# A change to a kernel

A Trainium2 kernel in raw Bass. Each change is traced through the code before it is run; then its result is given, and at the end why.

## The inputs

The reference program's inputs, by name, type and shape:

~~~text
x: float32 [16, 112, 256]
ctx_1024: float32 [16, 375, 256]
mask_BxS2_bf1: bool [16, 375]
mask_1x1xSxS2_ik1: int32 [1, 1, 112, 375]
g_xattn: float32 [4]
g_ffn: float32 [4]
L0_xattn_wq: float32 [256, 256]
L0_xattn_bq: float32 [256]
L0_xattn_wk: float32 [256, 256]
L0_xattn_bk: float32 [256]
L0_xattn_wv: float32 [256, 256]
L0_xattn_bv: float32 [256]
L0_xattn_ln_g: float32 [256]
L0_xattn_ln_b: float32 [256]
L0_xattn_kan_base_w: float32 [256, 256]
L0_xattn_kan_spline_w: float32 [256, 256, 8]
L0_xattn_kan_spline_scaler: float32 [256, 256]
L0_ffn_Wq: float32 [256, 256]
L0_ffn_routers: float32 [255, 256]
L0_ffn_leaf_keys: float32 [256, 256]
L0_ffn_leaf_values: float32 [256, 256]
L0_ffn_Wout_w: float32 [256, 256]
L0_ffn_Wout_b: float32 [256]
L1_xattn_Wq: float32 [1024, 256]
L1_xattn_Wkv: float32 [2048, 256]
L1_xattn_Wout: float32 [256, 1024]
L1_xattn_b_out: float32 [256]
L1_ffn_w1: float32 [8, 256, 128]
L1_ffn_b1: float32 [8, 128]
L1_ffn_w2: float32 [8, 128, 256]
L1_ffn_b2: float32 [8, 256]
L1_ffn_centroids: float32 [8, 256]
L1_ffn_w_route: float32 [8, 256]
L2_xattn_Wq: float32 [256, 256]
L2_xattn_bq: float32 [256]
L2_xattn_Wk: float32 [256, 256]
L2_xattn_bk: float32 [256]
L2_xattn_Wv: float32 [256, 256]
L2_xattn_bv: float32 [256]
L2_xattn_Wo: float32 [256, 256]
L2_xattn_bo: float32 [256]
L2_ffn_ln_w: float32 [256]
L2_ffn_Wg: float32 [256, 8]
L2_ffn_bg: float32 [8]
L2_ffn_W1a: float32 [8, 256, 1024]
L2_ffn_b1a: float32 [8, 1024]
L2_ffn_W1b: float32 [8, 256, 1024]
L2_ffn_b1b: float32 [8, 1024]
L2_ffn_W2: float32 [8, 1024, 256]
L2_ffn_b2: float32 [8, 256]
L3_xattn_Wq: float32 [256, 256]
L3_xattn_bq: float32 [256]
L3_xattn_Wk: float32 [256, 256]
L3_xattn_bk: float32 [256]
L3_xattn_Wv: float32 [256, 256]
L3_xattn_bv: float32 [256]
L3_xattn_Wo: float32 [256, 256]
L3_xattn_bo: float32 [256]
L3_ffn_w1: float32 [8, 704, 256]
L3_ffn_w2: float32 [8, 256, 704]
L3_ffn_w3: float32 [8, 704, 256]
L3_ffn_new_w1: float32 [1, 704, 256]
L3_ffn_new_w2: float32 [1, 256, 704]
L3_ffn_new_w3: float32 [1, 704, 256]
L3_ffn_gate_weight: float32 [8, 256]
L3_ffn_new_gate_weight: float32 [1, 256]
L3_ffn_gate_bias: float32 [1]
~~~

## The kernel

This version passes the check below. Parts that the changes do not touch are left out, as marked.

~~~python
from contextlib import ExitStack
import numpy as np
import concourse.bass as bass
from concourse import mybir
F32 = mybir.dt.float32
U8 = mybir.dt.uint8
I32 = mybir.dt.int32
ALU = mybir.AluOpType
ACT = mybir.ActivationFunctionType
AX = mybir.AxisListType
P = 128
B, S, D, SK = 16, 112, 256, 375
DC = D // P
KC = 3
KT = SK // KC
EPS = 1e-5
# ... lines 17 to 19 left out
        self.sem, self.per = new(name), per
    def at(self, b, k=0):
        return b * self.per + (k + 1)
def has(b, lag):
    return not isinstance(b, int) or b - lag >= 0
def more(b):
    return not isinstance(b, int) or b < B - 1
def exists(b):
    return not isinstance(b, int) or 0 <= b < B
# ... lines 29 to 38 left out
class Core:
# ... lines 40 to 63 left out
    def inverse_root(self, pool, t):
        return pool.tensor_tensor(t[:], t[:], self.minus_half[:].unsqueeze(1).to_broadcast([S, B, 1]), ALU.pow)
# ... lines 66 to 70 left out
        for dst, src, sem in self.requested:
# ... lines 72 to 74 left out
        for sem in self.spent_sems:
            pool.sem_clear(sem)
class Arena:
    def __init__(self, core, name, width):
        self.room, self.used = core.stack.enter_context(core.nc.sbuf_tensor(name, [P, width], F32)), 0
# ... lines 80 to 82 left out
    def take(self, shape):
        rows, *dims = shape
        begin, self.used = self.used, self.used + int(np.prod(dims))
        part = self.room[0:rows, begin:self.used]
        letters = "abc"[:len(dims)]
        if len(dims) == 1:
            return part
        return part.rearrange(f"p ({' '.join(letters)}) -> p {' '.join(letters)}", **dict(zip(letters, dims)))
class Norm:
    def __init__(self, core, sb, sig):
        self.core = core
        self.mv, self.rstd = sb("mv", [S, B, 2]), sb("rstd", [S, B, 1])
        self.s_mv, self.s_var = sig("ln_mv", 1), sig("ln_var", 1)
        self.ready = sig("rstd_ready", 1).sem
    def on_vector(self, dve):
        for b in range(B):
            dve.bn_aggr(self.mv[:, b, :], self.core.row_stats[:, b, :]).then_inc(self.s_mv.sem, 1)
        dve.wait_ge(self.s_mv.sem, B)
        dve.tensor_scalar(self.rstd[:], self.mv[:, :, 1:2], EPS, None, ALU.add).then_inc(self.s_var.sem, 1)
    def on_gpsimd(self, pool):
        pool.wait_ge(self.s_var.sem, 1)
        self.core.inverse_root(pool, self.rstd).then_inc(self.ready, 1)
def sub_names(ctx, nc, stage):
    sb = lambda n, s, d=F32: ctx.enter_context(nc.sbuf_tensor(f"{stage}_{n}", s, d))
    ps = lambda n, s, d=F32: ctx.enter_context(nc.psum_tensor(f"{stage}_{n}", s, d))
    return sb, ps
SKP = SK + 1
def batches(eng, body, lead, tail):
    body(-1, 1)
    for b in range(lead):
        body(b, b % 2)
    with eng.Fori(lead // 2, B // 2 - 1, 1) as j:
        body(j * 2, 0)
        body(j * 2 + 1, 1)
    for b in range(B - 2, B + tail):
# ... lines 118 to 124 stand in the diff
        [[], [("q", 4), ("k", 4)], [("k", 5), ("k", 6)], [("k", 7)]]],
    2: [[[], [("k", 0)], [("kr", 0)], [("xT",)]],
        [[], [("q", 0)], [("out",)], [("qr", 0)]],
        [[], [("v", 0, 0)], [("v", 1, 0)], [("v", 2, 0)]],
        [[], [("k", 1)], [("kr", 1)], [("rt",)]]],
    3: [[[], [("k", 0)], [("v", 0, 0)], [("xT",)]],
        [[], [("out",)], [("q", 0)], []],
        [[], [("v", 1, 0)], [], []],
        [[], [("k", 1)], [("v", 2, 0)], [("rt",)]]],
}
BANKS, TURNS = 3, 3
# ... lines 136 to 142 stand in the diff
def attention_stage(core, layer, heads, hd, scale, rope=False, mask=None, kan=False, moe=None):
    nc, dram = core.nc, core.dram
    x_all, ident, gate = core.x_all, core.ident, core.gates[:, layer:layer + 1]
    tag = f"a{layer}"
    DQ = heads * hd
    QC = DQ // P
    name = lambda n: f"L{layer}x_{n}"
    GH = 4
    NG = heads // GH
    WIDE = P // max(hd, 32)
    late = layer != 1
    divided = late and not kan
    cycles = CYCLES[layer]
    lead, tail = (4, 2) if kan else (2, 1)
    ring, places = [], 0
    for i in range(NG):
        for pos in range(TURNS + 1):
            for u in ([("turn", i, pos - 1)] if pos else []) + cycles[i][pos]:
                if u[0] != "rest":
                    ring.append((u, places % BANKS))
                places += 1
    assert places % BANKS == 0
    bank_of = dict(ring)
    jobs = [u for u, _ in ring if LAG[u[0]] == 1]
    index_of = {j: i for i, j in enumerate(jobs)}
    plain = lambda u: u[0] in ("k", "kr", "v", "xT", "qtok") or (u[0] == "q" and layer == 1)
    on_bank = {r: [j for j in jobs if plain(j) and bank_of[j] == r] for r in range(BANKS)}
# ... lines 170 to 174 left out
    OC = heads * hd // P
    o_parts = 2 if hd == 64 else 1
    o_blocks = OC // o_parts
    with ExitStack() as ctx:
# ... lines 179 to 195 left out
        if hd == 16:
            halves = room([P, 2])
            small += [(halves, "halves")]
        if kan:
# ... lines 200 to 216 left out
        for part, signal in ((small, s_small), (weights, s_w)):
            for dst, what in part:
                src = dram[name(what)]
                if what in ("bqrow", "bvrow", "bo"):
                    src = src.to_broadcast([S, D])
# ... lines 222 to 224 left out
        if kan:
# ... lines 226 to 233 left out
        qT = sb("qT", [P, 2, 2 if hd == 16 else 1, QC, S])
        kT = sb("kT", [P, 2, QC, SK])
        VW = max(hd, 32)
        v = sb("v", [KT, 2, KC, heads, VW])
        probs = sb("probs", [S, 2, GH, SKP])
        pT = sb("pT", [KT, 2, GH * KC, S])
        negmax = sb("negmax", [S, heads])
        rowsum = sb("rowsum", [S, 2, heads])
        rinv = sb("rinv", [S, heads])
        oT = sb("oT", [P, OC, S])
        if divided:
            rexp = sb("rexp", [S, heads, hd])
# ... lines 246 to 250 left out
        if hd == 16:
# ... lines 252 to 260 left out
        if kan:
            qtok = sb("qtok", [S, 2, D])
            res = sb("res", [S, D])
            stats2, mv2, rstd2 = sb("stats2", [S, 6]), sb("mv2", [S, 2]), sb("rstd2", [S, 1])
# ... lines 265 to 268 left out
            dist = sb("dist", [P, DC, 8, S])
            near2, near1 = sb("near2", [P, DC, 8, S]), sb("near1", [P, DC, 8, S])
# ... lines 271 to 273 left out
        full_ps = ps("full_ps", [P, BANKS, 512])
# ... lines 275 to 280 left out
        s_scores = sig("scores_ready", heads)
        s_max = sig("max_ready", heads if mask else heads // 2)
        s_probs = sig("probs_ready", heads)
# ... lines 284 to 287 left out
        s_scaled = sig("probs_scaled", heads)
# ... lines 289 to 301 left out
        if hd == 16:
# ... lines 303 to 306 left out
        if kan:
            s_setup = sig("setup", 1)
            s_k1, s_k2 = sig("kan_dve_early", KAN_EARLY), sig("kan_dve_late", KAN_LATE)
            s_ka1, s_ka2 = sig("kan_act_early", KAN_ACTS_EARLY), sig("kan_act_late", KAN_ACTS_LATE)
            s_kp = sig("kan_pool", KAN_POOLS)
            s_pow2 = sig("rstd2_ready", 1)
            s_oback = sig("o_turned", 1)
# ... lines 314 to 316 left out
        def copied(u, b):
            kind = u[0]
            if plain(u):
                r = bank_of[u]
# ... lines 321 to 333 left out
            if kind == "oback":
                return s_k1.sem, s_k1.at(b, KAN_RES - 1)
            if kind == "lnt":
                return s_k1.sem, s_k1.at(b, KAN_LNT)
            return s_x.sem, s_x.at(b)
        def ahead(t, par, i):
            if i + 1 < NG:
                return [(t, par, i + 1)] if exists(t) else []
            return [(t + 1, 1 - par, 0)] if exists(t + 1) else []
# ... lines 343 to 346 left out
        def head(i, a):
            return 8 * (i // 2) + 2 * a + i % 2 if hd == 16 else i * GH + a
        def uses_at(t, i, pos):
            return [u for u in cycles[i][pos] if u[0] != "rest" and exists(t + LAG[u[0]])]
        def v_of(par, t, part):
            if hd == 16:
                pairs = v[:, par, t].rearrange("p h w -> p (h w)").rearrange("p (j a d) -> p j a d", a=4, d=16)
                return pairs[:, :, 0::3, :]
            h = v_width // hd
            return v[:, par, t, part * h:(part + 1) * h, 0:hd]
        def v_job(job_ps):
            if hd == 16:
                return job_ps[0:KT, 0:v_width].rearrange("p (j e d) -> p j e d", e=2, d=16)
            return job_ps[0:KT, 0:v_width].rearrange("p (h d) -> p h d", d=hd)
        def q_of(par, n):
            if hd == 16:
                r = 32 * ((n % 8) // 2)
                return qT[r:r + 32, par, n % 2, n // 8, :], r, 32, n // 8
            at = n * hd
            return qT[at % P:at % P + hd, par, 0, at // P, :], at % P, hd, at // P
        with nc.Block() as block:
            @block.sync
            def _(sp):
                if mask == "scores":
                    sp.dma_start(mask_in[:, 0, :], dram["mask_scores"]).then_inc(s_maskin[0].sem, 16)
                def load(b, par, known):
# ... lines 373 to 376 left out
                    if mask == "keys":
# ... lines 378 to 380 left out
                        sp.dma_start(mask_in[:, par, :], dram["mask_keys"][b].to_broadcast([S, SK])).then_inc(s_maskin[par].sem, 16)
# ... lines 382 to 390 left out
            def _(pool):
# ... lines 392 to 404 left out
                def spread(b):
                    pool.wait_ge(s_rinv.sem, s_rinv.at(b))
                    pool.sem_inc(s_tick[3].sem, 1)
                    pool.tensor_copy(rexp[:], rinv[:].unsqueeze(2).to_broadcast([S, heads, hd])).then_inc(s_rexp.sem, 1)
                def kan_early(b):
                    pool.wait_ge(s_k1.sem, s_k1.at(b, KAN_VAR))
                    pool.tensor_tensor(rstd2[:], rstd2[:], core.minus_half[:], ALU.pow).then_inc(s_pow2.sem, 1)
                def square(b, c):
                    pool.wait_ge(s_ka2.sem, s_ka2.at(b, KAN_NEAR2[c]))
                    pool.sem_inc(s_tick[3].sem, 1)
                    pool.tensor_tensor(sq2[:, c], near2[:, c], near2[:, c], ALU.mult).then_inc(s_kp.sem, 1)
                def cube(b, c):
                    pool.wait_ge(s_kp.sem, s_kp.at(b, KAN_SQ2[c]))
                    pool.sem_inc(s_tick[3].sem, 1)
                    pool.tensor_tensor(near2[:, c], sq2[:, c], near2[:, c], ALU.mult).then_inc(s_kp.sem, 1)
                def add_bases(b, c):
                    pool.wait_ge(s_k2.sem, s_k2.at(b, KAN_CUBE1[c]))
                    pool.wait_ge(s_kp.sem, s_kp.at(b, KAN_CUBE2[c]))
                    if has(b, 1):
                        pool.wait_ge(s_out.sem, s_out.at(b - 1))
                    pool.sem_inc(s_tick[3].sem, 1)
                    pool.tensor_tensor(bases[:, c], near2[:, c], near1[:, c], ALU.add).then_inc(s_kp.sem, 1)
                def kan_body(t, par):
                    if exists(t - 2):
# ... lines 429 to 438 stand in the diff
                def body(t, par):
                    if exists(t + 1):
                        power(t + 1)
                    if rope and exists(t + 1):
                        rope_add(t + 1, 1 - par, 0)
                    if exists(t + 1):
                        if isinstance(t, int) and t == -1:
                            pool.wait_ge(s_bo.sem, 3 if late else 1)
                        add_bias(t + 1)
                    if divided and exists(t):
                        spread(t)
                    if rope and exists(t + 1):
                        rope_add(t + 1, 1 - par, 1)
                if kan:
                    power(0)
                batches(pool, kan_body if kan else body, lead, tail)
            @block.tensor
            def _(pe):
                pe.wait_ge(s_w.sem, 16 * len(weights))
                pe.wait_ge(s_small.sem, 16 * len(small))
                def bank_free(u, t):
                    k = ring.index((u, bank_of[u]))
                    for back in range(1, len(ring) + 1):
                        before, bank = ring[(k - back) % len(ring)]
                        b = t + LAG[before[0]] - (back > k)
                        if bank == bank_of[u] and exists(b):
                            pe.wait_ge(*copied(before, b))
                            break
                def run_use(u, t, par):
                    kind, b = u[0], t + LAG[u[0]]
                    par = par if LAG[kind] % 2 == 0 else 1 - par
                    use_ps = full_ps[:, bank_of[u], :]
# ... lines 471 to 479 left out
                    elif kind == "v":
                        if u == kv[0]:
                            in_ctx(pe, b, par)
                        _, k, part = u
                        for c in range(DC):
                            mm = pe.matmul(use_ps[0:KT, 0:v_width], ctxT[:, par, c, k * KT:(k + 1) * KT],
                                           wv[:, c, part * v_width:(part + 1) * v_width],
# ... lines 487 to 504 left out
                    elif kind == "qtok":
# ... lines 506 to 520 left out
                    elif kind == "oback":
# ... lines 522 to 524 left out
                        mm.then_inc(s_oback.sem, 1)
                    elif kind == "lnt":
                        pe.wait_ge(s_k1.sem, s_k1.at(b, KAN_RESN))
# ... lines 528 to 532 left out
                def kan_output(b, kan_ps):
                    if isinstance(b, int) and b == 0:
                        pe.wait_ge(s_setup.sem, 4 + DC)
                    pe.wait_ge(s_k2.sem, s_k2.at(b, KAN_SILU))
                    for c in range(DC):
                        pe.matmul(kan_ps, silu[:, c, :], base_w[:, c, :], start=(c == 0), stop=False)
                    for c in range(DC):
                        pe.wait_ge(s_kp.sem, s_kp.at(b, KAN_BASES[c]))
# ... lines 541 to 544 left out
                def scores(b, par, i):
# ... lines 546 to 550 left out
                    else:
                        needed = [("k", chunk), ("k", chunk + 1), ("q", chunk // 4 * 4)]
                        last_on = {bank_of[u]: u for u in sorted(needed, key=index_of.get)}
                        for u in last_on.values():
                            pe.wait_ge(*copied(u, b))
                    if i == 0:
                        if hd == 16:
# ... lines 558 to 569 left out
                def turn(b, i, k):
# ... lines 571 to 577 left out
                    for j in used:
                        a, t = divmod(j, KC)
                        mm = pe.transpose(full_ps[0:KT, bank_of["turn", i, k], (j % 4) * S:(j % 4 + 1) * S],
                                          probs[:, i % 2, a, t * KT:(t + 1) * KT], ident[0:S, 0:S])
                    mm.then_inc(s_turned.sem, 1)
                def pv(b, par, i):
# ... lines 584 to 591 left out
                    first, last = (i % 2 == 0, i % 2 == 1) if hd == 16 else (True, True)
                    for a0 in range(0, GH, WIDE):
                        block = i // 2 if hd == 16 else (i * GH + a0) // WIDE % 4
# ... lines 595 to 600 left out
                def body(t, par):
                    for i in range(NG):
                        for group in ahead(t, par, i):
                            scores(*group)
                        for group in behind(t, par, i):
                            pv(*group)
# ... lines 607 to 611 left out
                if hd == 16:
# ... lines 613 to 620 left out
            def _(act):
                act.wait_ge(s_small.sem, 16 * len(small))
                def copy_use(u, t, par):
# ... lines 624 to 627 left out
                    use_ps = full_ps[:, bank_of[u], :]
# ... lines 629 to 641 left out
                    elif kind == "v":
                        _, k, part = u
                        if hd == 16 and isinstance(b, int) and b < 2:
                            act.wait_ge(s_zero.sem, 1)
                        act.activation(v_of(par, k, part), v_job(use_ps), ACT.Copy).then_inc(free, 1)
                    elif kind == "xT":
                        if has(b, 1):
                            act.wait_ge(*job([j for j in jobs if j[0] in ("q", "qr", "qtok")][-1], b - 1))
# ... lines 650 to 655 left out
                    elif hd == 16:
# ... lines 657 to 665 left out
                def exps(b, par, i, which):
                    for a in which:
                        n, m = head(i, a), i * GH + a
                        act.wait_ge(s_max.sem, s_max.at(b, m if mask else m // 2))
                        src = masked[:, i % 2, a, :] if mask else sc_ps[:, a, 0:SK]
                        act.activation(probs[:, i % 2, a, 0:SK], src, ACT.Exp, bias=negmax[:, m:m + 1],
                                       scale=-1.0 if mask else 1.0,
                                       accum_out=rowsum[:, par, n:n + 1]).then_inc(s_probs.sem, 1)
                def copy_turn(b, i):
                    act.wait_ge(s_turned.sem, s_turned.at(b, TURNS * i))
                    act.activation(pT[:, i % 2, 0:4, :], full_ps[0:KT, bank_of["turn", i, 0], 0:4 * S]
                                   .rearrange("p (j s) -> p j s", j=4), ACT.Copy).then_inc(s_pTc[0].sem, 1)
                def copy_o(b, part):
                    act.wait_ge(s_pv.sem, s_pv.at(b, (part + 1) * NG // o_parts - 1))
                    if has(b, 1):
                        used = s_oback if kan else s_out
                        act.wait_ge(used.sem, used.at(b - 1))
                    act.activation(oT[:, part * o_blocks:(part + 1) * o_blocks, :],
                                   o_ps[:, 0:o_blocks * S].rearrange("p (c s) -> p c s", c=o_blocks),
                                   ACT.Copy).then_inc(s_o.sem, 1)
                def near(b, c, dst, reach):
                    act.wait_ge(s_ka1.sem, s_ka1.at(b, KAN_ABS[c]))
                    act.activation(dst[:, c], dist[:, c], ACT.Relu, scale=-1.0, bias=reach).then_inc(s_ka2.sem, 1)
                def near_two(b, c):
                    if has(b, 1):
                        act.wait_ge(s_kp.sem, s_kp.at(b - 1, KAN_BASES[c]))
                    near(b, c, near2, 2.0)
# ... lines 693 to 738 stand in the diff
                        groups = ahead(t, par, i)
                        for group in groups:
                            exps(*group, (0, 1))
                        if exists(t):
                            copy_turn(t, i)
                        for group in groups:
                            exps(*group, (2, 3))
                        if i == 0 and not divided and exists(t - 1):
                            copy_o(t - 1, o_parts - 1)
                        if o_parts == 2 and i == NG // 2 and exists(t):
                            copy_o(t, 0)
                        for pos in range(1, TURNS + 1):
                            copies(t, par, i, pos)
                if kan:
                    act.wait_ge(s_setup.sem, 2)
                batches(act, kan_body if kan else body, lead, tail)
            @block.vector
            def _(dve):
                dve.wait_ge(s_small.sem, 16 * len(small))
                def hold(sem, value):
                    dve.wait_ge(sem, value)
                    dve.sem_inc(s_tick[1].sem, 1)
                if hd == 16:
                    dve.memset(v[:], 0.0).then_inc(s_zero.sem, 1)
                if mask == "scores":
# ... lines 764 to 767 left out
                if kan:
                    dve.tensor_tensor(bqrow[:], bqrow[:], bvrow[:], ALU.add).then_inc(s_setup.sem, 1)
                    dve.tensor_scalar(bqs[:], bq[:], scale, None, ALU.mult).then_inc(s_setup.sem, 1)
                elif divided:
                    dve.tensor_copy(bvb[:], bv[:].unsqueeze(2).to_broadcast([P, OC, S])).then_inc(s_bo.sem, 1)
# ... lines 773 to 780 left out
                def norm_stats(b):
                    dve.bn_stats(stats[:], x_all[:, b, :]).then_inc(s_ln.sem, 1)
                    hold(s_ln.sem, s_ln.at(b, 0))
                    dve.bn_aggr(mv[:], stats[:]).then_inc(s_ln.sem, 1)
                    dve.wait_ge(s_ln.sem, s_ln.at(b, 1))
                    dve.tensor_scalar(rstd[:], mv[:, 1:2], EPS, None, ALU.add).then_inc(s_ln.sem, 1)
# ... lines 787 to 792 left out
                def make_mask(b, par):
                    in_ctx(dve, b, par, s_maskin)
                    if has(b, 2):
                        dve.wait_ge(s_max.sem, s_max.at(b - 2, heads - 1))
                    dve.tensor_scalar(mask_add[:, par, :], mask_in[:, par, :], 1.0, FLT_MAX, ALU.subtract, ALU.mult)\
                        .then_inc(s_mask.sem, 1)
                def copy_use(u, t, par):
                    if on_scalar(u) or u[0] in ("oback", "lnt"):
# ... lines 801 to 803 left out
                    use_ps = full_ps[:, bank_of[u], :]
                    free = copied(u, b)[0]
                    if kind == "out":
                        update(b, use_ps)
                        return
                    if kind == "kan":
# ... lines 810 to 826 left out
                    elif kind == "v":
                        _, k, part = u
                        dve.tensor_copy(v_of(par, k, part), v_job(use_ps)).then_inc(free, 1)
                    else:
                        dve.tensor_tensor(qtok[:, par, :], use_ps[0:S, 0:D], bqrow[:], ALU.add).then_inc(free, 1)
                def halve_q(b, par):
# ... lines 833 to 840 left out
                    if has(b, 2):
                        dve.wait_ge(s_scores.sem, s_scores.at(b - 2, heads - 1))
# ... lines 843 to 845 left out
                def row_max(b, par, i):
                    if mask == "keys" and i == 0:
                        dve.wait_ge(s_mask.sem, s_mask.at(b))
                    for a in range(GH) if mask else range(GH // 2):
                        m = i * GH + a
                        if mask:
                            hold(s_scores.sem, s_scores.at(b, m))
                            bias = mask_add[:, par if mask == "keys" else 0, :]
                            dve.tensor_tensor_reduce(out=masked[:, i % 2, a, :], in0=sc_ps[:, a, 0:SK], in1=bias,
                                                     scale=-1.0, scalar=FLT_MAX, op0=ALU.add, op1=ALU.min,
                                                     accum_out=negmax[:, m:m + 1]).then_inc(s_max.sem, 1)
                        else:
                            m = i * GH + 2 * a
                            dve.wait_ge(s_scores.sem, s_scores.at(b, m + 1))
                            dve.tensor_reduce(negmax[:, m:m + 2], sc_ps[:, 2 * a:2 * a + 2, 0:SK], AX.X, ALU.max,
                                              negate=True).then_inc(s_max.sem, 1)
                def invert(b, par):
                    dve.wait_ge(s_probs.sem, s_probs.at(b, heads - 1))
                    dve.reciprocal(rinv[:], rowsum[:, par, :]).then_inc(s_rinv.sem, 1)
                def scale_probs(b, par, i):
                    m = i * GH
                    dve.wait_ge(s_probs.sem, s_probs.at(b, m + GH - 1))
                    dve.reciprocal(rinv[:, m:m + GH], rowsum[:, par, m:m + GH]).then_inc(s_rinv.sem, 1)
                    hold(s_rinv.sem, s_rinv.at(b, i))
                    for a in range(GH):
                        dve.tensor_scalar(probs[:, i % 2, a, :], probs[:, i % 2, a, :], rinv[:, m + a:m + a + 1], None,
                                          ALU.mult).then_inc(s_scaled.sem, 1)
                def copy_turn(b, i, k):
                    dve.wait_ge(s_turned.sem, s_turned.at(b, TURNS * i + k))
                    dve.tensor_copy(pT[:, i % 2, 4 * k:4 * (k + 1), :], full_ps[0:KT, bank_of["turn", i, k], 0:4 * S]
                                    .rearrange("p (j s) -> p j s", j=4)).then_inc(s_pTc[1].sem, 1)
                def divide_o(b):
                    dve.wait_ge(s_pv.sem, s_pv.at(b, NG - 1))
                    dve.wait_ge(s_rtc.sem, s_rtc.at(b))
                    if has(b, 1):
                        dve.wait_ge(s_out.sem, s_out.at(b - 1))
                    dve.tensor_tensor(oT[:], o_ps[:, 0:OC * S].rearrange("p (c s) -> p c s", c=OC), rt[:], ALU.mult)\
                        .then_inc(s_o.sem, 1)
                def update(b, use_ps):
                    dve.wait_ge(s_out.sem, s_out.at(b))
                    if not kan:
                        dve.wait_ge(s_biased.sem, s_biased.at(b))
                    dve.scalar_tensor_tensor(out=x_all[:, b, :], in0=use_ps[0:S, 0:D], scalar=gate,
                                             in1=x_all[:, b, :], op0=ALU.mult, op1=ALU.add).then_inc(s_x.sem, 1)
# ... lines 890 to 909 stand in the diff
                            .then_inc(s_k1.sem, 1)
                    if part == 2:
                        dve.wait_ge(s_lnt.sem, s_lnt.at(b))
                        ln_ps = full_ps[:, bank_of[("lnt",)], :]
                        for c in range(DC):
                            dve.tensor_scalar(lnT[:, c, :], ln_ps[:, c * S:(c + 1) * S], lng[:, c:c + 1],
                                              lnb[:, c:c + 1], ALU.mult, ALU.add).then_inc(s_k1.sem, 1)
                        dve.wait_ge(s_k1.sem, s_k1.at(b, KAN_LNT))
                        if has(b, 1):
                            dve.wait_ge(s_ka2.sem, s_ka2.at(b - 1, KAN_NEAR1[1]))
                        for c in range(DC):
                            distance(c)
                def distance(c):
                    dve.scalar_tensor_tensor(
                        out=dist[:, c], in0=lnT[:, c, :].unsqueeze(1).to_broadcast([P, 8, S]), scalar=2.5,
                        in1=centers[:].unsqueeze(2).to_broadcast([P, 8, S]),
                        op0=ALU.mult, op1=ALU.subtract).then_inc(s_k1.sem, 1)
                def kan_silu(b):
                    if has(b, 1):
                        dve.wait_ge(s_out.sem, s_out.at(b - 1))
                    dve.wait_ge(s_ka1.sem, s_ka1.at(b, KAN_TANH))
                    dve.scalar_tensor_tensor(out=silu[:], in0=bend[:], scalar=1.0, in1=lnT[:], op0=ALU.add,
                                             op1=ALU.mult).then_inc(s_k2.sem, 1)
                def kan_cube(b, c):
                    dve.wait_ge(s_ka2.sem, s_ka2.at(b, KAN_SQ1[c]))
                    dve.scalar_tensor_tensor(out=near1[:, c], in0=sq1[:, c], scalar=-4.0,
                                             in1=near1[:, c], op0=ALU.mult, op1=ALU.mult).then_inc(s_k2.sem, 1)
                def copies(t, par, i, pos):
                    for u in uses_at(t, i, pos):
                        copy_use(u, t, par)
                def kan_body(t, par):
                    if isinstance(t, int) and t == 0:
# ... lines 942 to 976 stand in the diff
                    if exists(t - 2):
                        row_stats(t - 2)
                def body(t, par):
                    for i in range(NG):
                        groups = ahead(t, par, i)
                        for group in groups:
                            row_max(*group)
                        if i == 0 and divided and exists(t - 1):
                            divide_o(t - 1)
                        if divided and i == NG - 1 and exists(t):
                            invert(t, par)
                        if hd == 16 and i == 2 and exists(t + 1):
                            halve_q(t + 1, 1 - par)
                        if i == 0 and exists(t + 1):
                            if moe and isinstance(t, int) and t + 1 < lead:
                                dve.wait_ge(moe.x_in, 16 * (t + 2))
                            norm_stats(t + 1)
                        copies(t, par, i, 1)
                        if exists(t):
                            copy_turn(t, i, 1)
                        if i == 0 and exists(t + 1):
                            norm_apply(t + 1)
                            if mask == "keys":
                                make_mask(t + 1, 1 - par)
                        copies(t, par, i, 2)
                        if exists(t):
                            copy_turn(t, i, 2)
                        copies(t, par, i, 3)
                        if not late:
                            for group in groups:
                                scale_probs(*group)
                        if i == NG - 1 and exists(t - 1):
                            row_stats(t - 1)
                def kan_setup():
# ... lines 1011 to 1014 left out
                    for c in range(DC):
                        dve.tensor_tensor(spline_w[:, c], spline_w[:, c],
                                          scaler[:, c, :].unsqueeze(1).to_broadcast([P, 8, D]),
                                          ALU.mult).then_inc(s_setup.sem, 1)
                if kan:
                    norm_stats(0)
                    norm_apply(0)
                batches(dve, kan_body if kan else body, lead, tail)
def setup_stage(core):
    nc = core.nc
    core.x_rest_in = core.lasting("x_rest_in")
# ... lines 1026 to 1028 left out
    with nc.Block() as block:
        @block.sync
        def _(sp):
            sp.dma_start(core.gates[:], core.dram["gates"].to_broadcast([S, 8])).then_inc(s_g, 16)
# ... lines 1033 to 1048 left out
def tree_stage(core):
# ... lines 1050 to 1054 left out
    with ExitStack() as ctx:
# ... lines 1056 to 1086 left out
        with nc.Block() as block:
# ... lines 1088 to 1173 left out
            def _(dve):
# ... lines 1175 to 1181 left out
                def tree(g):
# ... lines 1183 to 1185 left out
                    for level in range(LEVELS):
# ... lines 1187 to 1194 left out
                        else:
                            ins = dve.tensor_tensor(below, paths[level - 1][:].unsqueeze(3)
                                                    .to_broadcast([S, 2, n, 2]), here, ALU.mult)
# ... lines 1198 to 1219 left out
class Plan:
# ... lines 1221 to 1225 left out
    def __init__(self, core, ctx, layer, E):
# ... lines 1227 to 1230 left out
        self.part = sb("part", [P, T])
# ... lines 1232 to 1234 left out
def route_stage(core, layer, E, moe):
# ... lines 1236 to 1241 left out
    with ExitStack() as ctx:
# ... lines 1243 to 1249 left out
        else:
# ... lines 1251 to 1256 left out
            loads += [(bg[:], dram[name("gate_bias")]), (number[:], dram[f"numbers{E}"].to_broadcast([S, E])),
                      (below[:], dram["below"]), (limits[:], dram["limits"].to_broadcast([S, LIMITS])),
                      (before[:], dram[f"before{E}"].to_broadcast([S, E * E])),
                      (tile_no[:], dram[f"tile_no{E}"]), (slot_no[:], dram["slot_no"].to_broadcast([S, P])),
                      (first_no[:], dram[f"first_no{E}"].to_broadcast([S, T])),
# ... lines 1262 to 1288 left out
            at, place = sb("at", [S, B, 8], mybir.dt.uint32), sb("place", [S, B, 8])
# ... lines 1290 to 1319 left out
        with nc.Block() as block:
# ... lines 1321 to 1441 left out
            def _(dve):
# ... lines 1443 to 1496 left out
                def done(ins):
                    steps[0] += 1
                    ins.then_inc(s_rt.sem, 1)
                    dve.wait_ge(s_rt.sem, steps[0])
                over_experts = lambda t: t.unsqueeze(2).to_broadcast([S, B, E])
# ... lines 1502 to 1523 left out
                else:
# ... lines 1525 to 1528 left out
                    every = number[:].unsqueeze(1).to_broadcast([S, B, E])
# ... lines 1530 to 1556 left out
                    counts = now[:, 2 * B - 1, :].unsqueeze(2).to_broadcast([S, E, LIMITS])
                    done(dve.tensor_tensor(over[:], counts, limits[:].unsqueeze(1).to_broadcast([S, E, LIMITS]),
                                           ALU.is_gt))
                    done(dve.tensor_reduce(tiles_of[:], over[:], AX.X, ALU.add))
                    done(dve.tensor_tensor(earlier[:], before[:], tiles_of[:].unsqueeze(1).to_broadcast([S, E, E]),
# ... lines 1562 to 1564 left out
                    done(dve.tensor_tensor(passed[:], tile_no[:].unsqueeze(2).to_broadcast([1, T, E]),
                                           ends[0:1].unsqueeze(1).to_broadcast([1, T, E]), ALU.is_ge))
# ... lines 1567 to 1572 left out
                    done(dve.tensor_tensor(new[:], new[:], first[:].unsqueeze(1).to_broadcast([S, 2 * B, E]), ALU.add))
# ... lines 1574 to 1579 left out
                    by_tile = lambda t: t.unsqueeze(2).to_broadcast([S, 2 * B, T])
                    done(dve.tensor_tensor(in_tile[:, :, 0, :], first_no[:].unsqueeze(1).to_broadcast([S, 2 * B, T]),
                                           by_tile(high[:]), ALU.is_equal))
                    for k in range(2):
                        dve.tensor_tensor(in_tile[:, k * B:(k + 1) * B, 1, :], in_tile[:, k * B:(k + 1) * B, 0, :],
                                          token[:].unsqueeze(2).to_broadcast([S, B, T]), ALU.mult)
                    done(dve.tensor_tensor(in_tile[:, :, 2, :], in_tile[:, :, 0, :],
                                           by_tile(share[:].rearrange("s k b -> s (k b)")), ALU.mult))
                    for c in range(0, 2 * B, SPOTS):
                        dve.tensor_tensor(at_slot[:, c:c + SPOTS, :],
                                          slot_no[:].unsqueeze(1).to_broadcast([S, SPOTS, P]),
                                          low[:, c:c + SPOTS].unsqueeze(2).to_broadcast([S, SPOTS, P]),
# ... lines 1592 to 1595 left out
                    dve.tensor_copy(plan.part[:], part_ps)
# ... lines 1597 to 1602 left out
def small_experts_stage(core, moe):
    nc, dram, x_all = core.nc, core.dram, core.x_all
    E = 8
    with ExitStack() as ctx:
# ... lines 1607 to 1621 left out
        with nc.Block() as block:
# ... lines 1623 to 1628 left out
            def groups(eng, body):
# ... lines 1630 to 1633 left out
            def _(pe):
# ... lines 1635 to 1654 left out
                groups(pe, body)
            @block.scalar
            def _(act):
# ... lines 1658 to 1665 left out
                groups(act, body)
            @block.vector
            def _(dve):
# ... lines 1669 to 1678 left out
                groups(dve, body)
    moe.stack.close()
def experts_stage(core, layer, E, F, moe, out=None):
# ... lines 1682 to 1694 left out
    with ExitStack() as ctx:
# ... lines 1696 to 1734 left out
        with nc.Block() as block:
# ... lines 1736 to 1760 left out
            def _(sp):
                if biased:
                    sp.dma_start(ln_w[:], dram[name("ln_w")]).then_inc(s_ln.sem, 16)
                def load(t, par):
# ... lines 1765 to 1775 left out
                    if biased:
                        sp.dma_start(b2[:, par], dram[name("b2")][bass.ds(e, 1), :].to_broadcast([P, D]))\
# ... lines 1778 to 1829 left out
            def _(act):
# ... lines 1831 to 1838 left out
                def body(t, par):
# ... lines 1840 to 1850 left out
                    if biased:
# ... lines 1852 to 1854 left out
                        act.activation(b2_part[:, par, :], b2[:, par, :], ACT.Copy, scale=plan.part[:, bass.ds(t, 1)])\
# ... lines 1856 to 1862 left out
            def _(dve):
                def body(t, par):
# ... lines 1865 to 1879 left out
                    part = plan.part[:, bass.ds(t, 1)]
                    if biased:
                        dve.wait_ge(s_b2.sem, s_b2.at(t))
                        dve.scalar_tensor_tensor(out=y_out[:, par, :], in0=y_ps[:, par, 0:D], scalar=part,
                                                 in1=b2_part[:, par, :], op0=ALU.mult, op1=ALU.add)\
                            .then_inc(s_y.sem, 1)
                    else:
                        dve.tensor_scalar(y_out[:, par, :], y_ps[:, par, 0:D], part, None, ALU.mult)\
# ... lines 1888 to 1893 left out
def flamingo(nc, dram, out):
    with ExitStack() as stack:
        core = Core(nc, dram, stack)
        moe = [None] + [Moe() for _ in range(3)]
        todo = [
            attention_stage(core, 0, heads=8, hd=32, scale=D ** -0.5, kan=True),
            tree_stage(core),
            attention_stage(core, 1, heads=16, hd=64, scale=64 ** -0.5, mask="keys"),
            route_stage(core, 1, 8, moe[1]),
            small_experts_stage(core, moe[1]),
            attention_stage(core, 2, heads=16, hd=16, scale=0.25, rope=True),
            route_stage(core, 2, 8, moe[2]),
            experts_stage(core, 2, 8, 1024, moe[2]),
            attention_stage(core, 3, heads=16, hd=16, scale=0.25, mask="scores", moe=moe[2]),
# ... lines 1908 to 2008 left out
~~~

## The check

Each version is built for the chip and then run in the instruction-level simulator with its race detector on. The run must end, and the outputs must be finite and agree with the reference within bounds. A version can fail by a data race, a semaphore race, a deadlock, NaN or inf, wrong values, a read of memory that it has not written, or a refusal by the build. The simulator fills memory that was never written with NaN and refuses most reads of bytes that still belong to an earlier tile.

## Change 1, to the kernel above

~~~diff
--- before.py
+++ after.py
@@ -118,7 +118,7 @@
         body(b, b % 2)
 CYCLES = {
     0: [[[("xT",)], [("k", 0)], [("q", 0), ("oback",)], [("v", 0, 0), ("k", 1)]],
-        [[], [("lnt",)], [("kan",)], [("v", 1, 0), ("qtok",), ("v", 2, 0), ("rest",)]]],
+        [[], [], [("lnt",), ("kan",)], [("v", 1, 0), ("qtok",), ("v", 2, 0), ("rest",)]]],
     1: [[[], [("v", 0, 0), ("v", 0, 1)], [("v", 1, 0)], [("v", 1, 1)]],
         [[], [("v", 2, 0), ("v", 2, 1)], [("out",)], [("xT",)]],
         [[], [("k", 0), ("q", 0)], [("k", 1), ("k", 2)], [("k", 3)]],
@@ -136,7 +136,7 @@
 LAG = {"k": 1, "kr": 1, "v": 1, "xT": 1, "q": 1, "qr": 1, "qtok": 1, "rt": 0, "turn": 0, "out": -1,
        "oback": -1, "lnt": -1, "kan": -2}
 KAN_RES, KAN_VAR, KAN_RESN, KAN_LNT, KAN_DIST, KAN_EARLY = 1, 4, 5, 7, (8, 9), 10
-KAN_SILU, KAN_CUBE1, KAN_LATE = 0, (1, 2), 3
+KAN_SILU, KAN_CUBE1, KAN_LATE = 2, (0, 1), 3
 KAN_TANH, KAN_ABS, KAN_ACTS_EARLY = 0, (1, 2), 3
 KAN_NEAR2, KAN_NEAR1, KAN_SQ1, KAN_ACTS_LATE = (0, 1), (2, 4), (3, 5), 6
 KAN_SQ2, KAN_CUBE2, KAN_BASES, KAN_POOLS = (0, 2), (1, 3), (4, 5), 6
@@ -429,10 +429,11 @@
                         for c in range(DC):
                             square(t - 2, c)
                             cube(t - 2, c)
+                    if exists(t - 2):
+                        add_bases(t - 2, 0)
                     if exists(t - 1):
                         kan_early(t - 1)
                     if exists(t - 2):
-                        add_bases(t - 2, 0)
                         add_bases(t - 2, 1)
                     if exists(t + 2):
                         power(t + 2)
@@ -693,46 +694,48 @@
                 def square(b, c):
                     act.wait_ge(s_ka2.sem, s_ka2.at(b, KAN_NEAR1[c]))
                     act.activation(sq1[:, c], near1[:, c], ACT.Square).then_inc(s_ka2.sem, 1)
-                def kan_early(b):
+                def bend_over(b):
                     act.wait_ge(s_k1.sem, s_k1.at(b, KAN_LNT))
                     act.activation(bend[:], lnT[:], ACT.Tanh, scale=0.5).then_inc(s_ka1.sem, 1)
-                    for c in range(DC):
-                        act.wait_ge(s_k1.sem, s_k1.at(b, KAN_DIST[c]))
-                        act.activation(dist[:, c], dist[:, c], ACT.Abs).then_inc(s_ka1.sem, 1)
+                def absolute(b, c):
+                    act.wait_ge(s_k1.sem, s_k1.at(b, KAN_DIST[c]))
+                    act.activation(dist[:, c], dist[:, c], ACT.Abs).then_inc(s_ka1.sem, 1)
+                def near_one(b, c):
+                    if has(b, 1):
+                        act.wait_ge(s_kp.sem, s_kp.at(b - 1, KAN_BASES[c]))
+                    near(b, c, near1, 1.0)
                 def copies(t, par, i, pos):
                     for u in uses_at(t, i, pos):
                         copy_use(u, t, par)
                 def kan_body(t, par):
                     groups = ahead(t, par, 0)
                     copies(t, par, 0, 0)
-                    if exists(t - 2):
-                        near(t - 2, 0, near1, 1.0)
-                        square(t - 2, 0)
+                    if exists(t):
+                        copy_turn(t, 0)
+                    if exists(t - 1):
+                        copy_o(t - 1, 0)
                     for group in groups:
                         exps(*group, (0, 1))
-                    if exists(t - 1):
-                        copy_o(t - 1, 0)
-                    if exists(t):
-                        copy_turn(t, 0)
+                    copies(t, par, 0, 1)
                     for group in groups:
-                        exps(*group, (2, 3))
-                    copies(t, par, 0, 1)
-                    if exists(t - 2):
-                        near(t - 2, 1, near1, 1.0)
-                        square(t - 2, 1)
+                        exps(*group, (2,))
                     copies(t, par, 0, 2)
+                    for group in groups:
+                        exps(*group, (3,))
                     copies(t, par, 0, 3)
                     groups = ahead(t, par, 1)
-                    for group in groups:
-                        exps(*group, (0, 1))
                     if exists(t):
                         copy_turn(t, 1)
                     for group in groups:
-                        exps(*group, (2, 3))
+                        exps(*group, (0, 1, 2, 3))
                     if exists(t - 1):
-                        kan_early(t - 1)
-                        near_two(t - 1, 0)
-                        near_two(t - 1, 1)
+                        bend_over(t - 1)
+                        for c in range(DC):
+                            absolute(t - 1, c)
+                            near_two(t - 1, c)
+                        for c in range(DC):
+                            near_one(t - 1, c)
+                            square(t - 1, c)
                     copies(t, par, 1, 3)
                 def body(t, par):
                     for i in range(NG):
@@ -890,20 +893,21 @@
                 def row_stats(b):
                     hold(s_x.sem, s_x.at(b))
                     dve.bn_stats(core.row_stats[:, b, :], x_all[:, b, :]).then_inc(s_stats.sem, 1)
-                def kan_early(b, par, part):
+                def kan_residual(b):
+                    dve.wait_ge(s_oback.sem, s_oback.at(b))
+                    back_ps = full_ps[0:S, bank_of[("oback",)], 0:D].rearrange("s (h d) -> s h d", d=hd)
+                    dve.tensor_tensor(res[:].rearrange("s (h d) -> s h d", d=hd), back_ps,
+                                      rinv[:].unsqueeze(2).to_broadcast([S, heads, hd]), ALU.mult).then_inc(s_k1.sem, 1)
+                def kan_variance(b, par):
                     def done(ins, k):
                         ins.then_inc(s_k1.sem, 1)
                         hold(s_k1.sem, s_k1.at(b, k))
-                    if part == 0:
-                        dve.wait_ge(s_oback.sem, s_oback.at(b))
-                        back_ps = full_ps[0:S, bank_of[("oback",)], 0:D].rearrange("s (h d) -> s h d", d=hd)
-                        dve.tensor_tensor(res[:].rearrange("s (h d) -> s h d", d=hd), back_ps,
-                                          rinv[:].unsqueeze(2).to_broadcast([S, heads, hd]), ALU.mult).then_inc(s_k1.sem, 1)
-                        dve.wait_ge(s_k1.sem, s_k1.at(b, 0))
-                        done(dve.tensor_tensor(res[:], res[:], qtok[:, par, :], ALU.add), KAN_RES)
-                        done(dve.bn_stats(stats2[:], res[:]), KAN_RES + 1)
-                        done(dve.bn_aggr(mv2[:], stats2[:]), KAN_RES + 2)
-                        dve.tensor_scalar(rstd2[:], mv2[:, 1:2], EPS, None, ALU.add).then_inc(s_k1.sem, 1)
+                    dve.wait_ge(s_k1.sem, s_k1.at(b, 0))
+                    done(dve.tensor_tensor(res[:], res[:], qtok[:, par, :], ALU.add), KAN_RES)
+                    done(dve.bn_stats(stats2[:], res[:]), KAN_RES + 1)
+                    done(dve.bn_aggr(mv2[:], stats2[:]), KAN_RES + 2)
+                    dve.tensor_scalar(rstd2[:], mv2[:, 1:2], EPS, None, ALU.add).then_inc(s_k1.sem, 1)
+                def kan_early(b, par, part):
                     if part == 1:
                         dve.wait_ge(s_pow2.sem, s_pow2.at(b))
                         dve.tensor_scalar(resn[:], res[:], mv2[:, 0:1], rstd2[:, 0:1], ALU.subtract, ALU.mult)\
@@ -942,35 +946,37 @@
                         kan_setup()
                     for group in ahead(t, par, 0):
                         row_max(*group)
+                    if exists(t - 2):
+                        kan_cube(t - 2, 0)
                     if exists(t):
                         copy_turn(t, 0, 1)
-                    if exists(t - 2):
-                        kan_silu(t - 2)
                     if exists(t - 1):
-                        kan_early(t - 1, 1 - par, 0)
+                        kan_residual(t - 1)
                     if exists(t):
                         copy_turn(t, 0, 2)
+                    if exists(t - 1):
+                        kan_variance(t - 1, 1 - par)
                     if exists(t - 2):
-                        kan_cube(t - 2, 0)
+                        kan_cube(t - 2, 1)
+                        kan_silu(t - 2)
+                    for group in ahead(t, par, 1):
+                        row_max(*group)
                     if exists(t - 1):
                         kan_early(t - 1, 1 - par, 1)
-                    for group in ahead(t, par, 1):
-                        row_max(*group)
-                    if exists(t - 2):
-                        kan_cube(t - 2, 1)
                     if exists(t):
                         copy_turn(t, 1, 1)
-                        invert(t, par)
                     if exists(t - 1):
                         kan_early(t - 1, 1 - par, 2)
+                    if exists(t):
+                        invert(t, par)
                     if exists(t + 2):
                         if isinstance(t, int) and t == -1:
                             dve.wait_ge(core.x_rest_in.sem, 16)
                         norm_stats(t + 2)
+                    if exists(t - 2):
+                        update(t - 2, full_ps[:, bank_of[("kan",)], :])
                     if exists(t):
                         copy_turn(t, 1, 2)
-                    if exists(t - 2):
-                        update(t - 2, full_ps[:, bank_of[("kan",)], :])
                     if exists(t + 2):
                         norm_apply(t + 2)
                     copies(t, par, 1, 3)
~~~

### Trace

1. Hunks in order.
 - `CYCLES[0]`: `lnt` moves from position 1 to position 2 of group 1; PSUM banks in `full_ps` may shift.
 - `KAN_SILU, KAN_CUBE1 = 2, (0, 1)`: indices in `s_k2`.
 - GpSimd `kan_body`: `add_bases(t-2, 0)` goes before `kan_early(t-1)`; `s_kp`, `s_pow2`.
 - ScalarE: `kan_early` is split into `bend_over` and `absolute`; `near_one` is new with a `s_kp` wait; near1 and square move from body t (b=t-2) to the preceding body (b=t-1); copies, `exps`, `copy_turn` and `copy_o` are reordered. Buffers `bend, dist, near1, near2, sq1`.
 - VectorE: part 0 becomes `kan_residual` and `kan_variance`; the body is reordered, with `row_max`, cubes, `kan_silu`, `invert` and `update` moved. Buffers `res, stats2, mv2, rstd2, rinv, silu, near1`.

2. Ring by hand (NG=2, 3 banks). Group 0 keeps its places: xT 0, turn00 1, k0 2, turn01 3, q0 4, oback 5, turn02 6, v0 7, k1 8. Group 1 before: turn10 9, lnt 10 (bank 1), turn11 11 (bank 2), kan 12. After: turn10 9 (bank 0), turn11 10 (bank 1), lnt 11 (bank 2), kan 12 (bank 0), turn12 13, v1 14, qtok 15, v2 16, rest 17. The total is 18, so `assert places % BANKS == 0` holds. Only turn11 and lnt exchange banks; the plain jobs keep theirs, so the `on_bank` counts are unchanged.

3. Are the exchanged banks freed? turn11 follows v0 on bank 1, lnt follows k1 on bank 2, turn12 follows turn11, and v1 follows lnt. `bank_free` walks the ring and waits on `copied(before, b)`. At t=15, v0 (b=16) does not exist, so the walk continues past q0 to turn00. At t=16, lnt (b=15) skips k1 and meets oback(15), whose signal is `s_k1.at(b, KAN_RES - 1)`, index 0, still the residual multiply. At t=17, kan(15) walks back to kan(14), `s_x`. The readers use `bank_of[...]`, so they follow the exchange. Closed.

4. `s_k2` counts. VectorE in body t for b=t-2: `kan_cube(…,0)`, `kan_cube(…,1)`, `kan_silu`, giving 3b+1, 3b+2, 3b+3. For b=0: 1, 2, 3; b=7: 22, 23, 24; b=15: 46, 47, 48. The constants agree. TensorE waits for silu at 3b+3, later than it used to be, but the cubes are needed by the bases anyway.

5. `s_ka1` and `s_ka2`. Issue order for b: tanh(0), abs0(1), near2[0](0), abs1(2), near2[1](1), near1[0](2), square(3), near1[1](4), square(5). These match TANH 0, ABS (1,2), NEAR2 (0,1), NEAR1 (2,4), SQ1 (3,5). `s_k1`: residual 0, variance 1 to 4, resn 5, lnT 6 and 7, dist 8 and 9. Total 10, as `KAN_EARLY`. `s_kp`: 0 to 3, then bases 4 and 5; `s_pow2` is another semaphore. All agree.

6. near1 is now rewritten for b=t-1 in the body where b=t-2 is still consumed. Could ScalarE overwrite it before VectorE cubes or GpSimd adds? `near_one` waits `s_kp.at(b - 1, KAN_BASES[c])`; `add_bases(b-1,c)` itself waited `s_k2.at(b, KAN_CUBE1[c])`. Both the cube's write and the add's read are finished. sq1[:, c] was read by that same cube, and `square` is issued after that wait. At b=0 there is no earlier user. Closed by the new wait. near2 has the same wait through `near_two`.

7. dist: `distance` for b waits `s_ka2.at(b - 1, KAN_NEAR1[1])`, index 4, after near2[0], near2[1], near1[0] and near1[1] of b-1. Every reader of dist is covered. That near1 ran at the end of ScalarE body t-1, so no cycle arises.

8. lnT and bend. VectorE overwrites lnT(t-1) in `kan_early(…, 2)`. Is tanh(t-2) finished? `kan_silu(t-2)` stands earlier and waits `KAN_TANH`. Is silu's own read finished? `s_lnt.at(t-1)` needs RESN(t-1), produced by a VectorE instruction issued after silu, so the queue's FIFO covers it. `bend_over(t-1)` waits LNT(t-1), also after silu's read of bend. silu's output is guarded by `s_out.at(b - 1)`.

9. rinv. `kan_residual(t-1)` reads what `invert(t-1)` wrote one body earlier. The Trainium skill warns that the VectorE drain alone does not make a same-engine read-after-write safe. After invert(13) comes `norm_stats(15)` with `hold(s_ln.sem, ...)`, a later VectorE completion. After invert(14) there is no `norm_stats(16)`, but `row_stats(12)` holds on `s_x`, incremented by `update(12)`, issued after invert. After invert(0), `norm_stats(2)` holds. Write after read: invert(t) comes after `s_k1.at(b, 0)` was waited in `kan_variance`. rowsum slot `par` is next written for t+2, after a later `row_max`.

10. Residual chain: variance begins with `dve.wait_ge(s_k1.sem, s_k1.at(b, 0))`, then `done` waits after each link. rstd2 goes VAR, pow on GpSimd, `s_pow2`, early part 1; mv2 was waited at RES+2. `done` is not used in the remaining `kan_early` parts, so the name is not missed. qtok[:, 1-par] is read before `copies(1,3)` rewrites it.

11. pT and probs. ScalarE's `copy_turn(t,0)` now precedes `exps(t,1)`. turn00 needs probs(t,0), made in body t-1. The slot 0 readers pv(t-1,0) are earlier on TensorE than turn00, and matmuls complete in program order. exps(t,1) writes probs slot 1 after `s_max`, which follows scores(t,1), after turn(t-1,1). `exps(...,(2,))` and `(3,)` keep the head order of `s_probs`.

12. Deadlock walk, middle trip t=7 (omitted lines hold the exact TensorE position loop; ring order and the `kan_output` lines give uses).
 - TensorE: scores(7,1), pv(6,1), xT(8), turn00. None needs ScalarE work of body 7 beyond the xT copy, which is first. ScalarE `copy_turn(7,0)`, then `copy_o(6)` waiting pv(6,1) and oback(5): available.
 - VectorE: row_max(7,1), cube(5,0) (SQ1[0] of 5 from ScalarE body 6), turn01 copy, residual(6). oback(6) needs copy_o(6) and bank 2, k0 copied; ScalarE's copy of k0 needs only exps heads 0,1.
 - q0 is copied after head 2, v0 and k1 after head 3; k1's bank waits for residual(6), already issued. turn02 copied, then variance(6).
 - GpSimd: squares(5), bases(5,0) on cube(5,0), then pow(6) on VAR, then bases(5,1) on cube(5,1). VectorE issues cube 0, VAR, cube 1 in the same sense. No cycle.
 - scores(8,0), row_max(8,0), early part 1, RESN. TensorE turn10, turn11 (v0 copied), then lnt(6). VectorE copies turn11 and then waits for lnt(6), which follows turn11. Then kan(5) on silu and bases(5,1).
 - VectorE `update(5)` before the turn12 copy: TensorE issues kan before turn12, so the order agrees; qtok on bank 0 waits for `s_x`.
 - ScalarE: bend_over(6) on LNT(6), near_two(6) on bases(5). v1, v2 follow.

13. Ends. t=-1: uses of t-1, t-2 are absent. t=0: no kan work, setup first. t=1: early(0), no cube. t=2: cube(0) after ScalarE body 1. t=16: early(15), cube(14); t=17: cube(15), bases(15), kan(15). `norm_apply(t+2)` waits for `power`, which stands after bases in GpSimd; bases need cubes already issued and `s_out.at(b - 1)`, from the body before. No missing partner.

14. Weighing: counts, banks, overwrites and the cross-engine order all close on printed lines. The riskiest new access is ScalarE's early rewrite of near1, closed by `act.wait_ge(s_kp.sem, s_kp.at(b - 1, KAN_BASES[c]))`. Residual risk lies in the omitted scores, pv and copy lines. The forecast is a pass.

Verdict before the run: it passes the check (chance of passing: 90 in 100).

### Result

The version passed the check. It also gave the right result on a Trainium2 chip.

## Why change 1 passed

A near version failed with a data race:

~~~text
RaceCondition: Single-core race (core 0)
READ(a0_silu) without proper synchronization with prior op WRITE(a0_silu) which is DVE instruction #470, but this READ is only synchronized with DVE instructions through #468.
Prior Instruction I-2965 : DVE TensorScalarPtr wait:S[a0_kan_act_early]>=46 out=[dt.float32@a0_silu_set:[[224, 128], [1, 224]]] in=[dt.float32@a0_bend_set:[[224, 128], [1, 224]], 1, dt.float32@a0_lnT_set:[[224, 128], [1, 224]]] op0=AluOpType.add reverse0=False op1=AluOpType.mult reverse1=False apply_transpose=False is_tensor_scalar_addr=False is_scalar_tensor_tensor=True is_tensor_tensor_scan=False negate_second_output=False  update:S[a0_kan_dve_late]++1
[cut]
~~~

From that version to this one:

~~~diff
--- before.py
+++ after.py
@@ -137,5 +137,5 @@
        "oback": -1, "lnt": -1, "kan": -2}
 KAN_RES, KAN_VAR, KAN_RESN, KAN_LNT, KAN_DIST, KAN_EARLY = 1, 4, 5, 7, (8, 9), 10
-KAN_SILU, KAN_CUBE1, KAN_LATE = 0, (1, 2), 3
+KAN_SILU, KAN_CUBE1, KAN_LATE = 2, (0, 1), 3
 KAN_TANH, KAN_ABS, KAN_ACTS_EARLY = 0, (1, 2), 3
 KAN_NEAR2, KAN_NEAR1, KAN_SQ1, KAN_ACTS_LATE = (0, 1), (2, 4), (3, 5), 6
~~~

`kan_output` reads `silu` on TensorE after `pe.wait_ge(s_k2.sem, s_k2.at(b, KAN_SILU))`. VectorE now increments `s_k2` in the order `kan_cube(t - 2, 0)`, `kan_cube(t - 2, 1)`, `kan_silu(t - 2)`. With `KAN_LATE` 3, batch b therefore ends its silu at 3b+3, which is what `KAN_SILU` = 2 asks for: 48 for b = 15. `KAN_CUBE1` = (0, 1) gives `add_bases` the values 46 and 47, each met by its own cube.

The near version kept `KAN_SILU, KAN_CUBE1 = 0, (1, 2)`. For b = 15 TensorE then waited for only 46, which the first cube meets. The message names the prior write as DVE #470 on `silu`, with a wait of 46 on the tanh semaphore; 15·3+1 = 46 is `KAN_TANH` of batch 15. The read is synchronized only through #468, two VectorE instructions earlier. That fits the first cube; the printed code puts the second cube between, though the message does not name either cube. The old cube indices were merely late: they waited for the second and third increments.

The deciding rule comes from code and message: a wait does not cover a producer issued after the increments that its value counts. This version also ran correctly on the chip; the near version on a chip is not run.

The trace in hindsight. The forecast was right. Step 4 decided it: it recounted `s_k2` against the new VectorE order, "3b+1, 3b+2, 3b+3", with 46, 47, 48 for b = 15. Step 14 named the `near1` rewrite as the riskiest access; its guard in step 6 holds on printed lines, but the near version's race lay in the index step 4 had checked. Step 11 and the TensorE order in step 12 rested partly on left-out lines (`behind`, the position loop, the waits of `scores` and `pv`), as did step 13 for `norm_apply`. The passing run settles those doubts for the checker, and the chip run gave the right result.

To carry over. When a change reorders instructions that increment one counting semaphore, recount each named index against the new issue order. An index left too low lets a consumer through on an earlier instruction's increment, while one left too high only waits longer here.
